# A change to a kernel

A Trainium2 kernel in raw Bass. Each change is traced through the code before it is run; then its result is given, and at the end why.

## The inputs

From the reference program:

~~~python
kernel_name = 'mk_recurrent_d1_jaxref_r8_36e326'
~~~

The reference program's inputs, by name, type and shape:

~~~text
L0_attn_x: float32 [16, 256, 128]
L0_attn_W_in: float32 [3, 128, 128]
L0_attn_b_in: float32 [3, 128]
L0_attn_params_log: float32 [3, 128]
L0_attn_W_mid: float32 [2, 128, 128]
L0_attn_b_mid: float32 [2, 128]
L0_attn_w1_w: float32 [128, 128]
L0_attn_w1_b: float32 [128]
L0_attn_w2_w: float32 [128, 128]
L0_attn_w2_b: float32 [128]
L0_attn_ln_g: float32 [128]
L0_attn_ln_b: float32 [128]
L0_ffn_W1: float32 [8, 128, 512]
L0_ffn_W2: float32 [8, 512, 128]
L0_ffn_Wg: float32 [128, 8]
L0_ffn_bg: float32 [8]
~~~

## The kernel

This version passes the check below. Parts that the changes do not touch are left out, as marked.

~~~python
from contextlib import ExitStack
import concourse.bass as bass
from concourse import mybir
P = 128
F32 = mybir.dt.float32
F32R = mybir.dt.float32r
BF16 = mybir.dt.bfloat16
I32 = mybir.dt.int32
ALU = mybir.AluOpType
ACT = mybir.ActivationFunctionType
AX_X = mybir.AxisListType.X
CH = 4
EPS = 1e-5
TWO_PI = 6.283185307179586
TWO_PI_HI = 6.28125
TWO_PI_LO = TWO_PI - TWO_PI_HI
def lru_moe(nc, x, W_small, columns, rows, W1, W2, Wg, bg, out):
    B, T, D = x.shape
    _, E, H = W1.shape
    NB = B * T // (P * CH)
    NT = NB * CH
    K = T // CH
    HALF = NB // 2
    BPH = B // 2
    COLS = BPH * K
    HC = H // P
    NTILE = NT + E - 1
    NTOK = B * T
    RING = 4
    NBLK = 2 * CH
    RW = D + 4
    XRING, GRING = 8, 8
    NWORD = -(-NTILE // RING)
    ACT_J = CH - 1
    FIRST = 2
    SP_LOADS, ACT_LOADS = (0, 2, 4, 6), (1, 3, 5, 7)
    STD_AFTER = (1, 5, 9)
    PE_GROUPS, DVE_GROUPS = (0, 1, 2, 4, 5, 6), (3, 7)
    WARM = 10
    WARM_FIRST = 16
    WARM_CARRY = 56
    XB = 4
    assert D == P and K * 2 == P and H == 512 and E == 8 and NB == 8
    xs_dram = nc.dram_tensor("sorted_rows", (NTILE * P, RW), F32, kind="Internal").ap()
    gate_dram = nc.dram_tensor("gate_rows", (NTOK, D), F32, kind="Internal").ap()
    ctx = ExitStack()
    with ctx:
        def sb(name, shape, dt=F32):
            return ctx.enter_context(nc.sbuf_tensor(name, shape, dt))
        def sem(name):
            return ctx.enter_context(nc.semaphore(name))
        bank = [ctx.enter_context(nc.psum_tensor(f"bank{i}", [P, 512], F32)) for i in range(8)]
        x_sb = sb("x_sb", [P, NB, CH, D])
        xn = sb("xn", [P, NT, RW])
        x_h = sb("x_h", [P, CH, NB * P], F32R)
        x_l = sb("x_l", [P, CH, NB * P], F32R)
# ... lines 57 to 59 left out
        wg_hl = sb("wg_hl", [P, 2 * E], F32R)
        wg_h, wg_l = wg_hl[:, 0:E], wg_hl[:, E:2 * E]
# ... lines 62 to 65 left out
        w1b_c, w2b_c = cols_sb[:, 8:9], cols_sb[:, 9:10]
        g_row = sb("g_row", [P, D])
        b_row = sb("b_row", [P, D])
        bg_row = sb("bg_row", [P, E])
        ident = sb("ident", [P, P])
        tri = sb("tri", [P, P], BF16)
        ones_b = sb("ones_b", [P, P], BF16)
        neg_half = sb("neg_half", [P, HALF])
        eps_c = sb("eps_c", [P, 1])
        unread = sb("unread", [P, 1])
# ... lines 76 to 81 left out
        pw = sb("pw", [P, 3, 2, CH + 1])
# ... lines 83 to 90 left out
        wT = sb("wT", [P, 2, D])
# ... lines 92 to 100 left out
        mv = sb("mv", [P, NT, 2])
        std = sb("std", [P, NT])
        rstd = sb("rstd", [P, NT])
        nmr = sb("nmr", [P, NT])
# ... lines 105 to 111 left out
        pick = sb("pick", [P, NT])
        cnt = sb("cnt", [P, E])
        cnti = sb("cnti", [P, E], I32)
        slot_f = sb("slot_f", [P, NT])
        slot = sb("slot", [P, NT], I32)
        starts = sb("starts", [P, E - 1])
        tex_f = sb("tex_f", [P, NWORD + 1, RING])
# ... lines 119 to 125 left out
        ones_f = rot[:, 3, 0:E * (NT + 1)]
# ... lines 127 to 144 left out
        early = blk[:, :, :].rearrange("p a b -> p (a b)")
        def part(at, *shape):
            n = 1
            for d in shape:
                n *= d
            names = " ".join("abc"[:len(shape)])
            return early[:, at:at + n].rearrange(f"p ({names}) -> p {names}", **dict(zip("abc", shape)))
        tv = part(0, CH - 1, 2, D)
        tvp = part(768, CH - 1, 2, D)
        wtmp = part(1536, 2, CH, D)
        lg = part(2816, NT, E)
        posm = part(2816, E, NT)
        cand = part(3072, NT, E)
        aug = part(3328, E, NT + 1)
        base = part(3592, E, NT + 1)
        onehot = early[:, 3856:3856 + E * NT // 2].bitcast(BF16).rearrange("p (e n) -> p e n", e=E)
        tcmp = fill[:, :, :].rearrange("p u c -> p (u c)")[:, 0:NTILE * (E - 1)].rearrange("p (t e) -> p t e", e=E - 1)
        m_0 = part(0, D)[:, :]
        x_in = [sem(f"x_in{i}") for i in range(NB)]
        par_in = sem("par_in")
        win_in = sem("win_in")
        wmid_in = sem("wmid_in")
        row_in = sem("row_in")
        up_in = sem("up_in")
        down_in = sem("down_in")
        const_ready = sem("const_ready")
        pool_step = sem("pool_step")
# ... lines 172 to 181 left out
        lam_ready = sem("lam_ready")
# ... lines 183 to 185 left out
        wT_ready = sem("wT_ready")
        tvp_ready = sem("tvp_ready")
# ... lines 188 to 190 left out
        vL_ready = sem("vL_ready")
# ... lines 192 to 201 left out
        rstd0_ready = sem("rstd0_ready")
# ... lines 203 to 208 left out
        xL_ready = sem("xL_ready")
        logits_done = sem("logits_done")
        onehot_ready = sem("onehot_ready")
        count_done = sem("count_done")
        slot_ready = sem("slot_ready")
        tex_ready = sem("tex_ready")
        vin_done = sem("vin_done")
# ... lines 216 to 251 left out
        ps_lg = bank[2]
        ps_rt = bank[3]
# ... lines 254 to 268 left out
        def bk(ap):
            return ap.rearrange("p (b k) -> p b k", k=K)
        def over_b(tab):
            return tab.unsqueeze(1).broadcast_to([P, BPH, K])
        def s_blk(b):
            hf, j = divmod(b, CH)
            return s_sb[:, hf * HALF:(hf + 1) * HALF, j, :]
        def q3(ap):
            return ap.rearrange("p (q d) -> p q d", d=D)
        def experts(eng, m):
            word = eng.value_load(tex[0:1, bass.ds(m, 1)], min_val=0, max_val=E ** 8 - 1)
            return [((word >> (3 * i)) & (E - 1)) * H for i in range(8)]
        block = ctx.enter_context(nc.Block())
        @block.sync
        def _(sp):
            for bb in range(NB):
                sp.dma_start(x_sb[:, bb, :, :], x_dram[bb]).then_inc(x_in[bb], 16)
                if bb == 1:
                    sp.dma_start(wg[:, :], Wg).then_inc(win_in, 16)
            sp.dma_start(w_small[:, 3:7, :], W_small[:, 3:7, :]).then_inc(wmid_in, 16)
            sp.dma_start(bg_row[:, :], bg.rearrange("(a d) -> a d", a=1).broadcast_to([P, E])).then_inc(row_in, 16)
            sp.dma_start(g_row[:, :], rows[0:1, :].broadcast_to([P, D])).then_inc(row_in, 16)
            sp.dma_start(b_row[:, :], rows[1:2, :].broadcast_to([P, D])).then_inc(row_in, 16)
            sp.wait_ge(fill_ready, 1)
            rounds = NTILE // RING
            whole = rounds * RING * P
            for u in range(RING):
                sp.dma_start(xs_dram[0:whole, :].rearrange("(i u p) c -> u p i c", u=RING, p=P)[u],
                             fill[:, u, :].unsqueeze(1).broadcast_to([P, rounds, RW])).then_inc(filled, 16)
            sp.dma_start(xs_dram[whole:NTILE * P, :].rearrange("(u p) c -> p u c", p=P),
                         fill[:, 0:NTILE - rounds * RING, :]).then_inc(filled, 16)
            sp.dma_start(up_w[:, :], up_dram).then_inc(up_in, 16)
            sp.dma_start(down_w[:, :], down_dram).then_inc(down_in, 16)
            sp.wait_ge(sorted_out, 16 * NT)
            sp.wait_ge(carry_ready, 4)
            for t in range(NTILE):
                if t >= XRING:
                    sp.wait_ge(xsT_ready, t - XRING + 1)
                sp.dma_start(xs_in[:, t % XRING, :], xs_dram[t * P:(t + 1) * P, :]).then_inc(xs_ld[t % XRING], 16)
            for r in range(GRING):
                sp.wait_ge(gate_out[r], 16 * ((NTILE - r + GRING - 1) // GRING))
            for bb in SP_LOADS:
                sp.dma_start(gate_in[:, bb, :, :], gate_v[bb]).then_inc(gate_ld[bb], 16)
            for bb in range(NB):
                if bb in PE_GROUPS:
                    sp.wait_ge(pe_sum, PE_GROUPS.index(bb) + 1)
                else:
                    sp.wait_ge(dve_sum, DVE_GROUPS.index(bb) + 1)
                sp.dma_start(out_dram[bb], x_sb[:, bb, :, :]).then_inc(stored, 16)
            sp.wait_ge(stored, 16 * NB)
        @block.gpsimd
        def _(pool):
            G = nc.gpsimd
            count = [0]
            def mark(ins):
                count[0] += 1
                ins.then_inc(pool_step, 1)
            def link(ins):
                mark(ins)
                pool.wait_ge(pool_step, count[0])
            mark(G.memset(ident[:], 0.0))
            mark(G.memset(tri[:], 1.0))
            mark(G.memset(fill[:], 0.0))
            G.memset(neg_half[:], -0.5)
            mark(G.memset(pw[:, :, :, 0:1], 0.0))
            mark(G.memset(tab[:, :, 0:1], 0.0))
            G.memset(eps_c[:], EPS).then_inc(eps_ready, 1)
            for i in range(RING):
                G.memset(eights[:, i:i + 1], float(E ** i))
# ... lines 338 to 348 left out
            G.iota(fill[:, :, D:RW].bitcast(I32), pattern=[[P, RING], [0, RW - D]],
                   base=NTOK, channel_multiplier=1).then_inc(fill_ready, 1)
            G.iota(xn[:, :, D:RW].bitcast(I32), pattern=[[P * CH, NB], [1, CH], [0, RW - D]],
                   base=0, channel_multiplier=CH).then_inc(const_ready, 1)
            mark(G.memset(pw[:, 1, :, 0:1], 1.0))
            mark(G.memset(tab[:, 1, 0:1], 1.0))
            for bb in range(2):
                n = slice(bb * CH, (bb + 1) * CH)
                pool.wait_ge(stat_ready, bb + 1)
                mark(G.tensor_scalar(std[:, n], mv[:, n, 1], EPS, None, ALU.add))
                link(G.tensor_scalar(nmr[:, n], mv[:, n, 0], -1.0, None, ALU.mult))
                link(G.tensor_tensor(rstd[:, n], std[:, n], neg_half[:], ALU.pow))
                G.tensor_tensor(nmr[:, n], nmr[:, n], rstd[:, n], ALU.mult).then_inc(rstd0_ready, 1)
            def normalise(bb):
                if bb >= 2:
                    pool.wait_ge(rstd_ready, bb // 2)
                for j in range(ACT_J, CH):
                    n = bb * CH + j
                    last = G.tensor_scalar(xn[:, n, 0:D], x_sb[:, bb, j, :], mv[:, n, 0:1], rstd[:, n:n + 1],
                                           ALU.subtract, ALU.mult)
                last.then_inc(xnp_ready, 1)
            def extend(powers, tmp, n):
                shape = list(powers[:, 1:3, ..., 0:n + 1].shape)
                re = powers[:, 1:2, ..., n:n + 1].broadcast_to(shape)
                im = powers[:, 2:3, ..., n:n + 1].broadcast_to(shape)
                a, b = tmp
                mark(G.tensor_tensor(a, powers[:, 1:3, ..., 0:n + 1], re, ALU.mult))
                link(G.tensor_tensor(b, powers[:, 0:2, ..., 0:n + 1], im, ALU.mult))
                link(G.tensor_tensor(powers[:, 1:3, ..., n:2 * n + 1], a, b, ALU.add))
                link(G.tensor_scalar(powers[:, 0, ..., n:2 * n + 1], powers[:, 2, ..., n:2 * n + 1], -1.0, None,
                                     ALU.mult))
            def extend_pw(n):
                extend(pw, [pwt[:, i, :, 0:2 * (n + 1)].rearrange("p a (c l) -> p a c l", c=2) for i in range(2)], n)
            pool.wait_ge(cs_ready, 1)
            link(G.tensor_scalar(pw[:, 1:3, 1, 1], pw[:, 1:3, 0, 1], mag[:, 0:1], None, ALU.mult))
            link(G.tensor_scalar(pw[:, 0, :, 1], pw[:, 2, :, 1], -1.0, None, ALU.mult))
            extend_pw(1)
            normalise(0)
            extend_pw(2)
            normalise(1)
            G.tensor_scalar(glam[:, :, :], pw[:, :, 1, :], pexp[:, 2:3], None, ALU.mult).then_inc(lam_ready, 1)
            normalise(2)
            pool.wait_ge(wT_ready, 1)
            for l in range(1, CH):
                G.tensor_scalar(tvp[:, l - 1, 0, :], wT[:, 1, :], pw[:, 2, 1, l:l + 1], None, ALU.mult)
                last = G.tensor_scalar(tvp[:, l - 1, 1, :], wT[:, 1, :], pw[:, 1, 1, l:l + 1], None, ALU.mult)
                if l == CH - 1:
                    last.then_inc(tvp_ready, 1)
                normalise(l + 2)
            for bb in range(CH + 2, NB):
                normalise(bb)
            pool.wait_ge(wmid_in, 16)
            G.tensor_scalar(gw[:, 0, :], wm[:, 0, :], pexp[:, 2:3], None, ALU.mult)
            mark(G.tensor_scalar(gw[:, 1, :], wm[:, 1, :], pexp[:, 2:3], -1.0, ALU.mult, ALU.mult))
            mark(G.tensor_scalar(lamt[:, 0, :, :], pw[:, 1:3, 1, 0:CH], bin_c[:, 0:1], None, ALU.mult))
            link(G.tensor_scalar(lamt[:, 1, :, :], pw[:, 0:2, 1, 0:CH], bin_c[:, 1:2], None, ALU.mult))
            mark(G.tensor_tensor(lamb[:, :, :], lamt[:, 0, :, :], lamt[:, 1, :, :], ALU.add))
            pool.wait_ge(pool_step, count[0])
            G.tensor_tensor(lamt[:, 0, :, 0:2], lamb[:, :, 0:2], lamb[:, :, 2:4], ALU.add).then_inc(gw_ready, 1)
            pool.wait_ge(gw_ready, 1)
            mark(G.tensor_tensor(vbias[:, 0:2], lamt[:, 0, :, 0], lamt[:, 0, :, 1], ALU.add))
            link(G.tensor_copy(tab[:, :, 1], pw[:, :, 0, CH]))
# ... lines 411 to 414 left out
            for hf in range(2):
                mark(G.memset(carry[hf].rearrange("p c (b k) -> p (c b) k", k=K)[:, :, 0:1], 0.0))
            pool.wait_ge(decay_ready, 1)
            mark(G.memset(bk(decay)[:, :, 0:1], 0.0))
            link(G.tensor_tensor(bm[:], bmid_c[:, 0:1], bmid_c[:, 1:2], ALU.subtract))
# ... lines 420 to 425 left out
            def inverse_std(pair):
                n = slice(2 * pair * HALF, 2 * (pair + 1) * HALF)
                pool.wait_ge(fstat_ready, 2 * pair + 2)
                link(G.tensor_scalar(fveps[:, n], fmv[:, n, 1], EPS, None, ALU.add))
                G.tensor_tensor(frstd[:, n], fveps[:, n], neg_half[:, 0:1].broadcast_to([P, 2 * HALF]),
                                ALU.pow).then_inc(frstd_ready, 2)
# ... lines 432 to 440 left out
        def _(act):
            S = nc.scalar
# ... lines 443 to 454 left out
            S.activation(pw[:, 1:3, 0, 1], ang[:, 4:6], ACT.Sin).then_inc(cs_ready, 1)
            def deviation(pair):
                act.wait_ge(stat_ready, 2 * pair + 2)
                n = slice(2 * pair * CH, 2 * (pair + 1) * CH)
                S.activation(std[:, n], mv[:, n, 1], ACT.Sqrt, bias=eps_c[:, 0:1]).then_inc(std_ready, 1)
            def normalise(bb):
                if bb < 2:
                    act.wait_ge(rstd0_ready, bb + 1)
                else:
                    act.wait_ge(rstd_ready, bb // 2)
                for j in range(ACT_J):
                    n = bb * CH + j
                    last = S.activation(xn[:, n, 0:D], x_sb[:, bb, j, :], ACT.Identity,
                                        bias=nmr[:, n:n + 1], scale=rstd[:, n:n + 1])
                last.then_inc(xn_ready, 1)
            def upper_x(bb):
                act.wait_ge(xT_done, bb + 1)
                S.copy(x_h[:, :, bb * P:(bb + 1) * P],
                       ps_x[bb % XB][:, :].rearrange("p (j c) -> p j c", j=CH)).then_inc(xH_ready, 1)
            act.wait_ge(eps_ready, 1)
            for bb in range(NB):
                normalise(bb)
                if bb % 2 and bb + 1 < NB:
                    deviation(bb // 2 + 1)
                if bb:
                    upper_x(bb - 1)
            upper_x(NB - 1)
            act.wait_ge(vT_done, 1)
            S.copy(v_h[:, 0, :, :], wi[:, 0:2, :])
            S.copy(v_h[:, 1:3, :, :], ps_vT[0][:, :])
            S.copy(v_h[:, 3, :, :], ps_vT[1][:, 0:2 * D]).then_inc(vH_ready, 1)
            act.wait_ge(lam_ready, 1)
            S.mul(decay, pw[:, 1, 1, 0:1].broadcast_to([P, COLS]), mag[:, 1:2]).then_inc(decay_ready, 1)
            act.wait_ge(row_in, 16 * 3)
            S.mul(g_row[:], g_row[:], 0.5).then_inc(row_ready, 1)
            S.mul(b_row[:], b_row[:], 0.5).then_inc(row_ready, 1)
            act.wait_ge(wmid_in, 16)
            for l in range(1, CH + 1):
                S.mul(wtmp[:, 0, l - 1, :], wm[:, 1, :], glam[:, 2, l:l + 1])
                last = S.mul(wtmp[:, 1, l - 1, :], wm[:, 1, :], glam[:, 1, l:l + 1])
            last.then_inc(wtmp_ready, 1)
            act.wait_ge(m0_ready, 1)
            S.copy(m_h[:, 0, :], m_0)
            S.copy(m_h[:, 1:CH, :], ps_m[:, D:CH * D]).then_inc(mH_ready, 1)
            def load_table(func):
                S.activation(unread[:], eps_c[:], func)
            def evict_o(b):
                act.wait_ge(o_done, b + 1)
                if b >= 4:
                    act.wait_ge(y_ready, b - 3)
                S.activation(outT[:, b % 4, :], ps_o[b % 4][:, :], ACT.Identity,
                             bias=obias[:, b % CH:b % CH + 1]).then_inc(outT_ready, 1)
            def gelu(k):
                act.wait_ge(w1_done, k + 1)
                if k == 0:
                    act.wait_ge(bc_ready, CH)
                if k >= 2:
                    act.wait_ge(w2_done, k - 1)
                S.activation(g1[:, k % 2, :], ps_1[k][:, :], ACT.Gelu, bias=w1b_c[:, 0:1]).then_inc(g1_ready, 1)
            def evict_y(k):
                act.wait_ge(yT_done, k + 1)
                S.copy(s_blk(k), q3(ps_y[k % 2][:, :])).then_inc(ytok_ready, 1)
            def upper_carry(c):
                act.wait_ge(carry_ready, 3 + c)
                S.copy(carry_h[:, c, :], carry[1][:, c, :]).then_inc(carryH_ready, 1)
# ... lines 520 to 542 left out
            def expert_weights(t, e):
                if t >= 2:
                    act.wait_ge(up_done, t - 1)
                S.copy(up_t[:, t % 2, :], up_w[:, bass.ds(e, H)]).then_inc(upw_ready, 1)
# ... lines 547 to 578 left out
        def _(dve):
            V = nc.vector
            count = [0]
            def mark(ins):
                count[0] += 1
                ins.then_inc(dve_step, 1)
            def settle():
                dve.wait_ge(dve_step, count[0])
            def link(ins):
                mark(ins)
                settle()
            def lower(dst, whole, upper):
                return V.tensor_tensor(dst, whole, upper.bitcast(F32), ALU.subtract)
            def stats(bb):
                dve.wait_ge(x_in[bb], 16)
                for j in range(CH):
                    mark(V.bn_stats(st[:, bb * CH + j, :], x_sb[:, bb, j, :]))
                settle()
                for j in range(CH):
                    last = V.bn_aggr(mv[:, bb * CH + j, :], st[:, bb * CH + j, :])
                last.then_inc(stat_ready, 1)
            def lower_x(bb):
                dve.wait_ge(xH_ready, bb + 1)
                lower(x_l[:, :, bb * P:(bb + 1) * P], ps_x[bb % XB][:, :].rearrange("p (j c) -> p j c", j=CH),
                      x_h[:, :, bb * P:(bb + 1) * P]).then_inc(xL_ready, 1)
            def inverse_std(pair):
                dve.wait_ge(std_ready, pair)
                n = slice(2 * pair * CH, 2 * (pair + 1) * CH)
                link(V.reciprocal(rstd[:, n], std[:, n]))
                V.scalar_tensor_tensor(out=nmr[:, n], in0=mv[:, n, 0], scalar=-1.0, in1=rstd[:, n],
                                       op0=ALU.mult, op1=ALU.mult).then_inc(rstd_ready, 1)
# ... lines 610 to 624 left out
            dve.wait_ge(wgH_ready, 1)
            lower(wg_l, wg[:], wg_h).then_inc(wgL_ready, 1)
            stats(4)
            inverse_std(1)
# ... lines 629 to 632 left out
            inverse_std(2)
            stats(7)
            lower_x(2)
            inverse_std(3)
            lower_x(3)
            dve.wait_ge(tvp_ready, 1)
            for l in range(1, CH):
                V.scalar_tensor_tensor(out=tv[:, l - 1, 0, :], in0=wT[:, 0, :], scalar=pw[:, 1, 1, l:l + 1],
                                       in1=tvp[:, l - 1, 0, :], op0=ALU.mult, op1=ALU.subtract)
                last = V.scalar_tensor_tensor(out=tv[:, l - 1, 1, :], in0=wT[:, 0, :], scalar=pw[:, 2, 1, l:l + 1],
                                              in1=tvp[:, l - 1, 1, :], op0=ALU.mult, op1=ALU.add)
            last.then_inc(tv_ready, 1)
            for bb in range(4, NB):
                lower_x(bb)
            dve.wait_ge(vH_ready, 1)
            lower(v_l[:, 0, :, :], wi[:, 0:2, :], v_h[:, 0, :, :])
            lower(v_l[:, 1:3, :, :], ps_vT[0][:, :], v_h[:, 1:3, :, :])
            lower(v_l[:, 3, :, :], ps_vT[1][:, 0:2 * D], v_h[:, 3, :, :]).then_inc(vL_ready, 1)
            dve.wait_ge(logits_done, 1)
            dve.wait_ge(row_in, 16 * 3)
            dve.wait_ge(const_ready, 1)
            parts = ps_lg[:, :].rearrange("p (n a e) -> p n a e", a=2, e=E)
            link(V.tensor_tensor(lg, parts[:, :, 0, :], bg_row[:].unsqueeze(1).broadcast_to([P, NT, E]), ALU.add))
            link(V.tensor_tensor(lg, lg, parts[:, :, 1, :], ALU.add))
            link(V.tensor_reduce(top[:], lg, AX_X, ALU.max))
            link(V.tensor_tensor(cand, lg, top[:].unsqueeze(2).broadcast_to([P, NT, E]), ALU.is_equal))
            link(V.tensor_tensor(cand, cand, e_minus[:].unsqueeze(1).broadcast_to([P, NT, E]), ALU.mult))
            link(V.tensor_reduce(pick[:], cand, AX_X, ALU.min))
            V.tensor_tensor(onehot, pick[:].unsqueeze(1).broadcast_to([P, E, NT]),
                            e_minus[:].unsqueeze(2).broadcast_to([P, E, NT]), ALU.is_equal).then_inc(onehot_ready, 1)
            dve.wait_ge(m_done, 1)
            V.tensor_tensor(m_0, ps_m[:, 0:D], wi[:, 2, :], ALU.add).then_inc(m0_ready, 1)
            dve.wait_ge(count_done, 1)
            before = ps_rt[:, 0:E * NT].rearrange("p (e n) -> p e n", e=E)
            link(V.tensor_copy(aug[:, :, 1:NT + 1], ps_rt[:, E * NT:2 * E * NT].rearrange("p (e n) -> p e n", e=E)))
            link(V.tensor_reduce(cnt[:], aug[:, :, 1:NT + 1], AX_X, ALU.add))
            link(V.tensor_scalar(cnti[:], cnt[:], float(P - 1), None, ALU.add))
            link(V.tensor_scalar(cnti[:], cnti[:], 7, 7, ALU.logical_shift_right, ALU.logical_shift_left))
            mark(V.memset(aug[:, 0, 0:1], 0.0))
            link(V.tensor_tensor(aug[:, 1:E, 0], cnti[:, 0:E - 1], cnt[:, 0:E - 1], ALU.subtract))
            link(V.tensor_tensor_scan(base.rearrange("p e n -> p (e n)"), ones_f,
                                      aug.rearrange("p e n -> p (e n)"), 0.0, ALU.mult, ALU.add))
            link(V.tensor_tensor(posm, before, base[:, :, 0:NT], ALU.add))
            link(V.tensor_tensor(posm, posm, onehot, ALU.mult))
            link(V.tensor_reduce(slot_f[:], posm.rearrange("p e n -> p n e"), AX_X, ALU.add))
            V.tensor_copy(starts[:], base[:, 1:E, 0])
            V.tensor_copy(slot[:], slot_f[:]).then_inc(slot_ready, 1)
            def rotate(hf):
                vr, vi = ps_v[hf]
                br, bi = vbias[:, 0:1], vbias[:, 1:2]
                dve.wait_ge(vin_done, 2 * hf + 2)
                if hf:
                    dve.wait_ge(carry_ready, 2 * hf)
                for dst, src, b, tb in ((ra, vr, br, cosk), (rb, vi, bi, sink), (rc, vi, bi, cosk), (rd, vr, br, sink)):
                    last = V.scalar_tensor_tensor(out=bk(dst), in0=bk(src[:]), scalar=b, in1=over_b(tb),
                                                  op0=ALU.add, op1=ALU.mult)
                last.then_inc(rot_ready, 1)
            def scan(hf):
                dve.wait_ge(rot_ready, hf + 1)
                mark(V.tensor_tensor(ra, ra, rb, ALU.add))
                link(V.tensor_tensor(rc, rc, rd, ALU.subtract))
                mark(V.tensor_tensor_scan(rb, decay, ra, 0.0, ALU.mult, ALU.add))
                mark(V.tensor_tensor_scan(rd, decay, rc, 0.0, ALU.mult, ALU.add))
            def rotate_back_products(hf, c):
                tab_r, tab_i = ((cosk, sink), (sink, cosk))[c]
                settle()
                if c:
                    dve.wait_ge(carry_ready, 2 * hf + 1)
                mark(V.tensor_tensor(bk(ra), bk(rb), over_b(tab_r), ALU.mult))
                mark(V.tensor_tensor(bk(rc), bk(rd), over_b(tab_i), ALU.mult))
            def rotate_back_sum(hf, c):
                settle()
                V.tensor_tensor(bk(carry[hf][:, c, :])[:, :, 1:K], bk(ra)[:, :, 0:K - 1],
                                bk(rc)[:, :, 0:K - 1], (ALU.subtract, ALU.add)[c]).then_inc(carry_ready, 1)
            def rotate_back(hf, c):
                rotate_back_products(hf, c)
                rotate_back_sum(hf, c)
# ... lines 710 to 717 left out
            def carry_weights(l):
                dve.wait_ge(wtmp_ready, 1)
                V.scalar_tensor_tensor(out=b_w[:, l - 1, :], in0=wm[:, 0, :], scalar=glam[:, 1, l:l + 1],
                                       in1=wtmp[:, 0, l - 1, :], op0=ALU.mult, op1=ALU.subtract)
                V.scalar_tensor_tensor(out=c_w[:, l - 1, :], in0=wm[:, 0, :], scalar=glam[:, 0, l:l + 1],
                                       in1=wtmp[:, 1, l - 1, :], op0=ALU.mult, op1=ALU.subtract).then_inc(bc_ready, 1)
            def block_sum(k):
                dve.wait_ge(w2_done, k + 1)
                if k >= 2:
                    dve.wait_ge(yT_done, k - 1)
                V.scalar_tensor_tensor(out=yT[:, k % 2, :], in0=ps_2[k][:, :], scalar=w2b_c[:, 0:1],
                                       in1=outT[:, k % 4, :], op0=ALU.add, op1=ALU.add).then_inc(y_ready, 1)
            def block_stats(k):
                dve.wait_ge(ytok_ready, k + 1)
                for q in range(HALF):
                    mark(V.bn_stats(fst[:, k * HALF + q, :], s_blk(k)[:, q, :]))
                settle()
                for q in range(HALF):
                    fin = V.bn_aggr(fmv[:, k * HALF + q, :], fst[:, k * HALF + q, :])
                fin.then_inc(fstat_ready, 1)
            def affine(k, q):
                n = k * HALF + q
                dve.wait_ge(row_ready, 2)
                dve.wait_ge(frstd_ready, k + 1)
                link(V.scalar_tensor_tensor(out=s_blk(k)[:, q, :], in0=s_blk(k)[:, q, :], scalar=fmv[:, n, 0:1],
                                            in1=g_row[:], op0=ALU.subtract, op1=ALU.mult))
                last = V.scalar_tensor_tensor(out=s_blk(k)[:, q, :], in0=s_blk(k)[:, q, :], scalar=frstd[:, n:n + 1],
                                              in1=b_row[:], op0=ALU.mult, op1=ALU.add)
                if q == HALF - 1:
                    last.then_inc(affine_ready, 1)
            def lower_carry(c):
                dve.wait_ge(carryH_ready, c + 1)
                lower(carry_l[:, c, :], carry[1][:, c, :], carry_h[:, c, :]).then_inc(carryL_ready, 1)
            def expert_table():
                dve.wait_ge(filled, 16 * (RING + 1))
                dve.wait_ge(const_ready, 1)
                link(V.tensor_tensor(tcmp, tile_at[:].unsqueeze(2).broadcast_to([P, NTILE, E - 1]),
                                     starts[:].unsqueeze(1).broadcast_to([P, NTILE, E - 1]), ALU.is_ge))
                link(V.tensor_reduce(tex_f[:].rearrange("p m i -> p (m i)")[:, 0:NTILE], tcmp, AX_X, ALU.add))
                link(V.tensor_tensor(tex_f[:], tex_f[:], eights[:].unsqueeze(1).broadcast_to([P, NWORD + 1, RING]),
                                     ALU.mult))
                link(V.tensor_reduce(tex_r[:], tex_f[:], AX_X, ALU.add))
                V.scalar_tensor_tensor(out=tex[:], in0=tex_r[:, 1:NWORD + 1, 0], scalar=float(E ** RING),
                                       in1=tex_r[:, 0:NWORD, 0], op0=ALU.mult, op1=ALU.add).then_inc(tex_ready, 1)
            def copy_xs(t):
                dve.wait_ge(xsT_done, t + 1)
                V.tensor_copy(xsT[:, t % 2, :], ps_xs[t % 2][:, 0:P])
                V.tensor_copy(token[:, t:t + 1], xs_in[:, t % XRING, D:D + 1].bitcast(I32)).then_inc(xsT_ready, 1)
            def silu2(t):
                dve.wait_ge(th_ready, t + 1)
                if t >= GRING:
                    dve.wait_ge(gate_out[t % GRING], 16 * (t // GRING))
                V.scalar_tensor_tensor(out=gate[:, t % GRING, :], in0=th[:, t % 2, :], scalar=1.0,
                                       in1=ps_dn[t % 2][:, 0:D], op0=ALU.add, op1=ALU.mult).then_inc(gate_ready, 1)
# ... lines 772 to 821 left out
        def _(pe):
            mm, tr = nc.tensor.matmul, nc.tensor.transpose
            def mm3(dst, a_h, a_l, b_h, b_l, start, stop):
                mm(dst, a_h, b_h, start=start, stop=False)
                mm(dst, a_h, b_l, start=False, stop=False)
                return mm(dst, a_l, b_h, start=False, stop=stop)
# ... lines 828 to 831 left out
            def logits(bb):
                pe.wait_ge(xL_ready, bb + 1)
                for j in range(CH):
                    n = bb * CH + j
                    tok = slice(bb * P, (bb + 1) * P)
                    dst = ps_lg[:, 2 * n * E:2 * (n + 1) * E]
                    mm(dst, x_h[:, j, tok], wg_hl[:, :], start=True, stop=False)
                    last = mm(dst[:, 0:E], x_l[:, j, tok], wg_h, start=False, stop=True)
                return last
            def busy(n, dst):
                for _ in range(n):
                    mm(dst[:, 0:P], ones_b[:], ones_b[:], start=True, stop=True)
            pe.wait_ge(wgL_ready, 1)
            for bb in range(NB):
                busy(WARM_FIRST if bb == 0 else WARM, ps_rt)
                pe.wait_ge(xn_ready, bb + 1)
                pe.wait_ge(xnp_ready, bb + 1)
                if bb >= XB:
                    pe.wait_ge(xL_ready, bb - XB + 1)
                for j in range(CH):
                    last = tr(ps_x[bb % XB][:, j * P:(j + 1) * P], xn[:, bb * CH + j, 0:D], ident[:])
                last.then_inc(xT_done, 1)
                if bb == NB - 1:
                    pe.wait_ge(tv_ready, 1)
                    for i in range(2 * (CH - 1)):
                        l, c = divmod(i, 2)
                        v = tr(ps_vT[i // 4][:, (i % 4) * D:(i % 4 + 1) * D], tv[:, l, c, :], ident[:])
                    v.then_inc(vT_done, 1)
                if bb >= 3:
                    logits(bb - 3)
            logits(NB - 3)
            logits(NB - 2)
            logits(NB - 1).then_inc(logits_done, 1)
            pe.wait_ge(vL_ready, 1)
            def chunk_sums(hf, c, steps=range(CH)):
                cols = slice(hf * COLS, (hf + 1) * COLS)
                for i in steps:
                    l = CH - 1 - i
                    last = mm3(ps_v[hf][c][:, :], v_h[:, l, c, :], v_l[:, l, c, :], x_h[:, i, cols], x_l[:, i, cols],
                               start=(i == 0), stop=(i == CH - 1))
                if i == CH - 1:
                    last.then_inc(vin_done, 1)
            chunk_sums(0, 0, range(FIRST))
            pe.wait_ge(gw_ready, 1)
            for l in range(CH):
                w = wT[:, :, :] if l == 0 else tv[:, l - 1, :, :]
                mm(ps_m[:, l * D:(l + 1) * D], w[:, 0, :], gw[:, 0, :], start=True, stop=False)
                mm(ps_m[:, l * D:(l + 1) * D], w[:, 1, :], gw[:, 1, :], start=False, stop=True)
            mm(ps_mb[:, 0:CH], gw[:, 0, :], lamb[:, 0, :], start=True, stop=False)
            mm(ps_mb[:, 0:CH], gw[:, 1, :], lamb[:, 1, :], start=False, stop=True).then_inc(m_done, 1)
            pe.wait_ge(onehot_ready, 1)
            hot = onehot.rearrange("p e n -> p (e n)")
            mm(ps_rt[:, 0:E * NT], tri[:], hot, start=True, stop=True)
            mm(ps_rt[:, E * NT:2 * E * NT], ones_b[:], hot, start=True, stop=True).then_inc(count_done, 1)
            chunk_sums(0, 0, range(FIRST, CH))
            chunk_sums(0, 1)
            chunk_sums(1, 0)
            chunk_sums(1, 1)
            pe.wait_ge(mL_ready, 1)
            def inputs(b):
                hf, j = divmod(b, CH)
                cols = slice(hf * COLS, (hf + 1) * COLS)
                if b == CH - 1:
                    pe.wait_ge(slot_ready, 1)
                if b >= 4:
                    pe.wait_ge(outT_ready, b - 3)
                for i in range(j + 1):
                    mm3(ps_o[b % 4][:, :], m_h[:, j - i, :], m_l[:, j - i, :], x_h[:, i, cols], x_l[:, i, cols],
                        start=(i == 0), stop=False)
# ... lines 901 to 914 left out
            def w1(k):
                pe.wait_ge(outT_ready, k + 1)
                if k == 0:
                    pe.wait_ge(rot_ready, 1)
                if 0 < k < NBLK - 1:
                    pe.wait_ge(g1_ready, k)
                mm(ps_1[k][:, :], w1s, outT[:, k % 4, :], start=True, stop=True).then_inc(w1_done, 1)
            def w2(k):
                pe.wait_ge(g1_ready, k + 1)
                if 0 < k < NBLK - 1:
                    pe.wait_ge(y_ready, k)
                mm(ps_2[k][:, :], w2s, g1[:, k % 2, :], start=True, stop=True).then_inc(w2_done, 1)
            def rows_y(k):
                pe.wait_ge(y_ready, k + 1)
                if k == 0:
                    pe.wait_ge(rot_ready, 2)
                if k >= 2:
                    pe.wait_ge(ytok_ready, k - 1)
                for q in range(HALF):
                    fin = tr(ps_y[k % 2][:, q * P:(q + 1) * P], yT[:, k % 2, q * P:(q + 1) * P], ident[:])
                fin.then_inc(yT_done, 1)
# ... lines 936 to 972 left out
            def transpose_x(t):
                r = t % XRING
                pe.wait_ge(xs_ld[r], 16 * (t // XRING + 1))
                if t < 2:
                    pe.wait_ge(outT_ready, NBLK)
                tr(ps_xs[t % 2][:, 0:P], xs_in[:, r, 0:D], ident[:]).then_inc(xsT_done, 1)
            def up(t):
                pe.wait_ge(xsT_ready, t + 1)
                pe.wait_ge(upw_ready, t + 1)
                if t < 2:
                    pe.wait_ge(g1_ready, NBLK)
                else:
                    pe.wait_ge(hT_ready, t - 1)
                for c in range(HC):
                    last = mm(ps_up[t % 2][:, c * P:(c + 1) * P], up_t[:, t % 2, c * P:(c + 1) * P], xsT[:, t % 2, :],
                              start=True, stop=True)
                last.then_inc(up_done, 1)
            def down(t, e):
                dst = ps_dn[t % 2][:, 0:D]
                pe.wait_ge(hT_ready, t + 1)
                if t < 2:
                    pe.wait_ge(down_in, 16)
                    pe.wait_ge(y_ready, NBLK)
                else:
                    pe.wait_ge(gate_ready, t - 1)
                for c in range(HC):
                    last = mm(dst, hT[:, t % RING, c * P:(c + 1) * P], down_w[:, bass.ds(e + c * D, D)],
                              start=(c == 0), stop=(c == HC - 1))
                last.then_inc(down_done, 1)
# ... lines 1002 to 1024 left out
def kernel(L0_attn_x, L0_attn_W_in, L0_attn_b_in, L0_attn_params_log, L0_attn_W_mid, L0_attn_b_mid,
# ... lines 1026 to 1030 left out
    E, H, D = L0_ffn_W2.shape
# ... lines 1032 to 1045 left out
    for name, value in laid_out.items():
        a = np.ascontiguousarray(value)
        arrays[f"{name}_dram"] = a
        args.append(nc.dram_tensor(f"{name}_dram", a.shape, mybir.dt.from_np(a.dtype), kind="ExternalInput").ap())
    out = nc.dram_tensor("out_dram", L0_attn_x.shape, F32, kind="ExternalOutput").ap()
# ... lines 1051 to 1054 left out
~~~

## The check

Each version is built for the chip and then run in the instruction-level simulator with its race detector on. The run must end, and the outputs must be finite and agree with the reference within bounds. A version can fail by a data race, a semaphore race, a deadlock, NaN or inf, wrong values, a read of memory that it has not written, or a refusal by the build. The simulator fills memory that was never written with NaN and refuses most reads of bytes that still belong to an earlier tile.

## Change 1, to the kernel above

~~~diff
--- before.py
+++ after.py
@@ -31,7 +31,7 @@
     RW = D + 4
     XRING, GRING = 8, 8
     NWORD = -(-NTILE // RING)
-    ACT_J = CH - 1
+    ACT_J = CH // 2
     FIRST = 2
     SP_LOADS, ACT_LOADS = (0, 2, 4, 6), (1, 3, 5, 7)
     STD_AFTER = (1, 5, 9)
@@ -66,7 +66,8 @@
         w1b_c, w2b_c = cols_sb[:, 8:9], cols_sb[:, 9:10]
         g_row = sb("g_row", [P, D])
         b_row = sb("b_row", [P, D])
-        bg_row = sb("bg_row", [P, E])
+        bias_row = sb("bias_row", [1, 2 * E])
+        ones_row = sb("ones_row", [1, P])
         ident = sb("ident", [P, P])
         tri = sb("tri", [P, P], BF16)
         ones_b = sb("ones_b", [P, P], BF16)
@@ -112,6 +113,8 @@
         pick = sb("pick", [P, NT])
         cnt = sb("cnt", [P, E])
         cnti = sb("cnti", [P, E], I32)
+        pads = sb("pads", [P, E + 1])
+        shift = sb("shift", [P, E])
         slot_f = sb("slot_f", [P, NT])
         slot = sb("slot", [P, NT], I32)
         starts = sb("starts", [P, E - 1])
@@ -155,8 +158,8 @@
         lg = part(2816, NT, E)
         posm = part(2816, E, NT)
         cand = part(3072, NT, E)
-        aug = part(3328, E, NT + 1)
-        base = part(3592, E, NT + 1)
+        prefix = early[:, 3328:3328 + (E * NT + 8) // 2].bitcast(BF16)[:, 0:E * NT + 1]
+        base = part(3592, 1, 16)
         onehot = early[:, 3856:3856 + E * NT // 2].bitcast(BF16).rearrange("p (e n) -> p e n", e=E)
         tcmp = fill[:, :, :].rearrange("p u c -> p (u c)")[:, 0:NTILE * (E - 1)].rearrange("p (t e) -> p t e", e=E - 1)
         m_0 = part(0, D)[:, :]
@@ -165,6 +168,7 @@
         win_in = sem("win_in")
         wmid_in = sem("wmid_in")
         row_in = sem("row_in")
+        bias_in = sem("bias_in")
         up_in = sem("up_in")
         down_in = sem("down_in")
         const_ready = sem("const_ready")
@@ -209,6 +213,8 @@
         xL_ready = sem("xL_ready")
         logits_done = sem("logits_done")
         onehot_ready = sem("onehot_ready")
+        prefix_ready = sem("prefix_ready")
+        total_done = sem("total_done")
         count_done = sem("count_done")
         slot_ready = sem("slot_ready")
         tex_ready = sem("tex_ready")
@@ -285,8 +291,9 @@
                 sp.dma_start(x_sb[:, bb, :, :], x_dram[bb]).then_inc(x_in[bb], 16)
                 if bb == 1:
                     sp.dma_start(wg[:, :], Wg).then_inc(win_in, 16)
+                if bb == 3:
+                    sp.dma_start(bias_row[:, 0:E], bg.rearrange("(a d) -> a d", a=1)).then_inc(bias_in, 16)
             sp.dma_start(w_small[:, 3:7, :], W_small[:, 3:7, :]).then_inc(wmid_in, 16)
-            sp.dma_start(bg_row[:, :], bg.rearrange("(a d) -> a d", a=1).broadcast_to([P, E])).then_inc(row_in, 16)
             sp.dma_start(g_row[:, :], rows[0:1, :].broadcast_to([P, D])).then_inc(row_in, 16)
             sp.dma_start(b_row[:, :], rows[1:2, :].broadcast_to([P, D])).then_inc(row_in, 16)
             sp.wait_ge(fill_ready, 1)
@@ -328,6 +335,10 @@
                 pool.wait_ge(pool_step, count[0])
             mark(G.memset(ident[:], 0.0))
             mark(G.memset(tri[:], 1.0))
+            G.memset(bias_row[:, E:2 * E], 0.0)
+            G.memset(ones_row[:], 1.0)
+            G.memset(prefix[:, 0:1], 0.0)
+            G.memset(pads[:, 0:1], 0.0)
             mark(G.memset(fill[:], 0.0))
             G.memset(neg_half[:], -0.5)
             mark(G.memset(pw[:, :, :, 0:1], 0.0))
@@ -352,7 +363,7 @@
                    base=0, channel_multiplier=CH).then_inc(const_ready, 1)
             mark(G.memset(pw[:, 1, :, 0:1], 1.0))
             mark(G.memset(tab[:, 1, 0:1], 1.0))
-            for bb in range(2):
+            def first_std(bb):
                 n = slice(bb * CH, (bb + 1) * CH)
                 pool.wait_ge(stat_ready, bb + 1)
                 mark(G.tensor_scalar(std[:, n], mv[:, n, 1], EPS, None, ALU.add))
@@ -360,12 +371,14 @@
                 link(G.tensor_tensor(rstd[:, n], std[:, n], neg_half[:], ALU.pow))
                 G.tensor_tensor(nmr[:, n], nmr[:, n], rstd[:, n], ALU.mult).then_inc(rstd0_ready, 1)
             def normalise(bb):
-                if bb >= 2:
+                if bb < 2:
+                    pool.wait_ge(rstd0_ready, bb + 1)
+                else:
                     pool.wait_ge(rstd_ready, bb // 2)
                 for j in range(ACT_J, CH):
                     n = bb * CH + j
-                    last = G.tensor_scalar(xn[:, n, 0:D], x_sb[:, bb, j, :], mv[:, n, 0:1], rstd[:, n:n + 1],
-                                           ALU.subtract, ALU.mult)
+                    last = G.tensor_scalar(xn[:, n, 0:D], x_sb[:, bb, j, :], rstd[:, n:n + 1], nmr[:, n:n + 1],
+                                           ALU.mult, ALU.add)
                 last.then_inc(xnp_ready, 1)
             def extend(powers, tmp, n):
                 shape = list(powers[:, 1:3, ..., 0:n + 1].shape)
@@ -379,23 +392,18 @@
                                      ALU.mult))
             def extend_pw(n):
                 extend(pw, [pwt[:, i, :, 0:2 * (n + 1)].rearrange("p a (c l) -> p a c l", c=2) for i in range(2)], n)
+            first_std(0)
+            normalise(0)
+            first_std(1)
+            normalise(1)
+            normalise(2)
             pool.wait_ge(cs_ready, 1)
             link(G.tensor_scalar(pw[:, 1:3, 1, 1], pw[:, 1:3, 0, 1], mag[:, 0:1], None, ALU.mult))
             link(G.tensor_scalar(pw[:, 0, :, 1], pw[:, 2, :, 1], -1.0, None, ALU.mult))
             extend_pw(1)
-            normalise(0)
             extend_pw(2)
-            normalise(1)
             G.tensor_scalar(glam[:, :, :], pw[:, :, 1, :], pexp[:, 2:3], None, ALU.mult).then_inc(lam_ready, 1)
-            normalise(2)
-            pool.wait_ge(wT_ready, 1)
-            for l in range(1, CH):
-                G.tensor_scalar(tvp[:, l - 1, 0, :], wT[:, 1, :], pw[:, 2, 1, l:l + 1], None, ALU.mult)
-                last = G.tensor_scalar(tvp[:, l - 1, 1, :], wT[:, 1, :], pw[:, 1, 1, l:l + 1], None, ALU.mult)
-                if l == CH - 1:
-                    last.then_inc(tvp_ready, 1)
-                normalise(l + 2)
-            for bb in range(CH + 2, NB):
+            for bb in range(3, NB):
                 normalise(bb)
             pool.wait_ge(wmid_in, 16)
             G.tensor_scalar(gw[:, 0, :], wm[:, 0, :], pexp[:, 2:3], None, ALU.mult)
@@ -471,21 +479,41 @@
                 act.wait_ge(xT_done, bb + 1)
                 S.copy(x_h[:, :, bb * P:(bb + 1) * P],
                        ps_x[bb % XB][:, :].rearrange("p (j c) -> p j c", j=CH)).then_inc(xH_ready, 1)
+            def cross_terms():
+                act.wait_ge(lam_ready, 1)
+                for l in range(1, CH):
+                    S.mul(tvp[:, l - 1, 0, :], wT[:, 1, :], pw[:, 2, 1, l:l + 1])
+                    last = S.mul(tvp[:, l - 1, 1, :], wT[:, 1, :], pw[:, 1, 1, l:l + 1])
+                last.then_inc(tvp_ready, 1)
             act.wait_ge(eps_ready, 1)
-            for bb in range(NB):
-                normalise(bb)
-                if bb % 2 and bb + 1 < NB:
-                    deviation(bb // 2 + 1)
-                if bb:
-                    upper_x(bb - 1)
-            upper_x(NB - 1)
+            normalise(0)
+            S.activation(unread[:], eps_c[:], ACT.Sqrt)
+            deviation(1)
+            normalise(1)
+            upper_x(0)
+            normalise(2)
+            upper_x(1)
+            deviation(2)
+            normalise(3)
+            upper_x(2)
+            cross_terms()
+            normalise(4)
+            upper_x(3)
+            deviation(3)
+            normalise(5)
+            upper_x(4)
+            normalise(6)
+            upper_x(5)
+            normalise(7)
             act.wait_ge(vT_done, 1)
             S.copy(v_h[:, 0, :, :], wi[:, 0:2, :])
             S.copy(v_h[:, 1:3, :, :], ps_vT[0][:, :])
             S.copy(v_h[:, 3, :, :], ps_vT[1][:, 0:2 * D]).then_inc(vH_ready, 1)
+            upper_x(6)
+            upper_x(7)
             act.wait_ge(lam_ready, 1)
             S.mul(decay, pw[:, 1, 1, 0:1].broadcast_to([P, COLS]), mag[:, 1:2]).then_inc(decay_ready, 1)
-            act.wait_ge(row_in, 16 * 3)
+            act.wait_ge(row_in, 16 * 2)
             S.mul(g_row[:], g_row[:], 0.5).then_inc(row_ready, 1)
             S.mul(b_row[:], b_row[:], 0.5).then_inc(row_ready, 1)
             act.wait_ge(wmid_in, 16)
@@ -633,8 +661,6 @@
             inverse_std(2)
             stats(7)
             lower_x(2)
-            inverse_std(3)
-            lower_x(3)
             dve.wait_ge(tvp_ready, 1)
             for l in range(1, CH):
                 V.scalar_tensor_tensor(out=tv[:, l - 1, 0, :], in0=wT[:, 0, :], scalar=pw[:, 1, 1, l:l + 1],
@@ -642,41 +668,46 @@
                 last = V.scalar_tensor_tensor(out=tv[:, l - 1, 1, :], in0=wT[:, 0, :], scalar=pw[:, 2, 1, l:l + 1],
                                               in1=tvp[:, l - 1, 1, :], op0=ALU.mult, op1=ALU.add)
             last.then_inc(tv_ready, 1)
-            for bb in range(4, NB):
-                lower_x(bb)
+            inverse_std(3)
+            lower_x(3)
+            lower_x(4)
+            lower_x(5)
             dve.wait_ge(vH_ready, 1)
             lower(v_l[:, 0, :, :], wi[:, 0:2, :], v_h[:, 0, :, :])
             lower(v_l[:, 1:3, :, :], ps_vT[0][:, :], v_h[:, 1:3, :, :])
             lower(v_l[:, 3, :, :], ps_vT[1][:, 0:2 * D], v_h[:, 3, :, :]).then_inc(vL_ready, 1)
+            lower_x(6)
+            lower_x(7)
             dve.wait_ge(logits_done, 1)
-            dve.wait_ge(row_in, 16 * 3)
             dve.wait_ge(const_ready, 1)
             parts = ps_lg[:, :].rearrange("p (n a e) -> p n a e", a=2, e=E)
-            link(V.tensor_tensor(lg, parts[:, :, 0, :], bg_row[:].unsqueeze(1).broadcast_to([P, NT, E]), ALU.add))
-            link(V.tensor_tensor(lg, lg, parts[:, :, 1, :], ALU.add))
+            link(V.tensor_tensor(lg, parts[:, :, 0, :], parts[:, :, 1, :], ALU.add))
             link(V.tensor_reduce(top[:], lg, AX_X, ALU.max))
             link(V.tensor_tensor(cand, lg, top[:].unsqueeze(2).broadcast_to([P, NT, E]), ALU.is_equal))
             link(V.tensor_tensor(cand, cand, e_minus[:].unsqueeze(1).broadcast_to([P, NT, E]), ALU.mult))
             link(V.tensor_reduce(pick[:], cand, AX_X, ALU.min))
             V.tensor_tensor(onehot, pick[:].unsqueeze(1).broadcast_to([P, E, NT]),
                             e_minus[:].unsqueeze(2).broadcast_to([P, E, NT]), ALU.is_equal).then_inc(onehot_ready, 1)
+            dve.wait_ge(onehot_ready, 1)
+            V.tensor_tensor_scan(prefix[:, 1:E * NT + 1], ones_f[:, 0:E * NT], onehot.rearrange("p e n -> p (e n)"), 0.0,
+                                 ALU.mult, ALU.add).then_inc(prefix_ready, 1)
+            dve.wait_ge(total_done, 1)
+            total = ps_rt[:, E * NT:E * NT + E + 1]
+            before = ps_rt[:, 0:E * NT].rearrange("p (e n) -> p e n", e=E)
+            link(V.tensor_copy(base[:, 0, 0:E + 1], total))
+            link(V.tensor_tensor(cnt[:], base[:, 0, 1:E + 1], base[:, 0, 0:E], ALU.subtract))
+            link(V.tensor_scalar(cnti[:], cnt[:], float(P - 1), None, ALU.add))
+            link(V.tensor_scalar(cnti[:], cnti[:], 7, 7, ALU.logical_shift_right, ALU.logical_shift_left))
+            link(V.tensor_tensor(pads[:, 1:E + 1], cnti[:], cnt[:], ALU.subtract))
+            link(V.tensor_tensor_scan(shift[:], ones_f[:, 0:E], pads[:, 0:E], 0.0, ALU.mult, ALU.add))
+            dve.wait_ge(count_done, 1)
+            link(V.tensor_tensor(posm, before, shift[:].unsqueeze(2).broadcast_to([P, E, NT]), ALU.add))
+            link(V.tensor_tensor(posm, posm, onehot, ALU.mult))
+            link(V.tensor_reduce(slot_f[:], posm.rearrange("p e n -> p n e"), AX_X, ALU.add))
+            V.tensor_tensor(starts[:], base[:, 0, 1:E], shift[:, 1:E], ALU.add)
+            V.tensor_copy(slot[:], slot_f[:]).then_inc(slot_ready, 1)
             dve.wait_ge(m_done, 1)
             V.tensor_tensor(m_0, ps_m[:, 0:D], wi[:, 2, :], ALU.add).then_inc(m0_ready, 1)
-            dve.wait_ge(count_done, 1)
-            before = ps_rt[:, 0:E * NT].rearrange("p (e n) -> p e n", e=E)
-            link(V.tensor_copy(aug[:, :, 1:NT + 1], ps_rt[:, E * NT:2 * E * NT].rearrange("p (e n) -> p e n", e=E)))
-            link(V.tensor_reduce(cnt[:], aug[:, :, 1:NT + 1], AX_X, ALU.add))
-            link(V.tensor_scalar(cnti[:], cnt[:], float(P - 1), None, ALU.add))
-            link(V.tensor_scalar(cnti[:], cnti[:], 7, 7, ALU.logical_shift_right, ALU.logical_shift_left))
-            mark(V.memset(aug[:, 0, 0:1], 0.0))
-            link(V.tensor_tensor(aug[:, 1:E, 0], cnti[:, 0:E - 1], cnt[:, 0:E - 1], ALU.subtract))
-            link(V.tensor_tensor_scan(base.rearrange("p e n -> p (e n)"), ones_f,
-                                      aug.rearrange("p e n -> p (e n)"), 0.0, ALU.mult, ALU.add))
-            link(V.tensor_tensor(posm, before, base[:, :, 0:NT], ALU.add))
-            link(V.tensor_tensor(posm, posm, onehot, ALU.mult))
-            link(V.tensor_reduce(slot_f[:], posm.rearrange("p e n -> p n e"), AX_X, ALU.add))
-            V.tensor_copy(starts[:], base[:, 1:E, 0])
-            V.tensor_copy(slot[:], slot_f[:]).then_inc(slot_ready, 1)
             def rotate(hf):
                 vr, vi = ps_v[hf]
                 br, bi = vbias[:, 0:1], vbias[:, 1:2]
@@ -835,13 +866,16 @@
                     n = bb * CH + j
                     tok = slice(bb * P, (bb + 1) * P)
                     dst = ps_lg[:, 2 * n * E:2 * (n + 1) * E]
-                    mm(dst, x_h[:, j, tok], wg_hl[:, :], start=True, stop=False)
-                    last = mm(dst[:, 0:E], x_l[:, j, tok], wg_h, start=False, stop=True)
+                    mm(dst, x_h[:, j, tok], wg_hl[:, :], start=False, stop=False)
+                    last = mm(dst[:, 0:E], x_l[:, j, tok], wg_h, start=False, stop=(n == NT - 1))
                 return last
             def busy(n, dst):
                 for _ in range(n):
                     mm(dst[:, 0:P], ones_b[:], ones_b[:], start=True, stop=True)
             pe.wait_ge(wgL_ready, 1)
+            pe.wait_ge(bias_in, 16)
+            mm(ps_lg[:, :], ones_row[:, :], bias_row[:, :].unsqueeze(1).broadcast_to([1, NT, 2 * E]),
+               start=True, stop=False)
             for bb in range(NB):
                 busy(WARM_FIRST if bb == 0 else WARM, ps_rt)
                 pe.wait_ge(xn_ready, bb + 1)
@@ -851,18 +885,14 @@
                 for j in range(CH):
                     last = tr(ps_x[bb % XB][:, j * P:(j + 1) * P], xn[:, bb * CH + j, 0:D], ident[:])
                 last.then_inc(xT_done, 1)
-                if bb == NB - 1:
+                if bb == NB - 2:
                     pe.wait_ge(tv_ready, 1)
                     for i in range(2 * (CH - 1)):
                         l, c = divmod(i, 2)
                         v = tr(ps_vT[i // 4][:, (i % 4) * D:(i % 4 + 1) * D], tv[:, l, c, :], ident[:])
                     v.then_inc(vT_done, 1)
-                if bb >= 3:
-                    logits(bb - 3)
-            logits(NB - 3)
-            logits(NB - 2)
-            logits(NB - 1).then_inc(logits_done, 1)
-            pe.wait_ge(vL_ready, 1)
+                if bb >= 2:
+                    logits(bb - 2)
             def chunk_sums(hf, c, steps=range(CH)):
                 cols = slice(hf * COLS, (hf + 1) * COLS)
                 for i in steps:
@@ -871,7 +901,12 @@
                                start=(i == 0), stop=(i == CH - 1))
                 if i == CH - 1:
                     last.then_inc(vin_done, 1)
+            pe.wait_ge(vL_ready, 1)
             chunk_sums(0, 0, range(FIRST))
+            logits(NB - 2)
+            chunk_sums(0, 0, range(FIRST, CH))
+            logits(NB - 1).then_inc(logits_done, 1)
+            chunk_sums(0, 1, range(FIRST))
             pe.wait_ge(gw_ready, 1)
             for l in range(CH):
                 w = wT[:, :, :] if l == 0 else tv[:, l - 1, :, :]
@@ -879,12 +914,13 @@
                 mm(ps_m[:, l * D:(l + 1) * D], w[:, 1, :], gw[:, 1, :], start=False, stop=True)
             mm(ps_mb[:, 0:CH], gw[:, 0, :], lamb[:, 0, :], start=True, stop=False)
             mm(ps_mb[:, 0:CH], gw[:, 1, :], lamb[:, 1, :], start=False, stop=True).then_inc(m_done, 1)
-            pe.wait_ge(onehot_ready, 1)
+            pe.wait_ge(prefix_ready, 1)
             hot = onehot.rearrange("p e n -> p (e n)")
-            mm(ps_rt[:, 0:E * NT], tri[:], hot, start=True, stop=True)
-            mm(ps_rt[:, E * NT:2 * E * NT], ones_b[:], hot, start=True, stop=True).then_inc(count_done, 1)
-            chunk_sums(0, 0, range(FIRST, CH))
-            chunk_sums(0, 1)
+            mm(ps_rt[:, E * NT:E * NT + E + 1], ones_b[:], prefix[:, 0:E * NT + 1:NT], start=True,
+               stop=True).then_inc(total_done, 1)
+            mm(ps_rt[:, 0:E * NT], tri[:], hot, start=True, stop=False)
+            mm(ps_rt[:, 0:E * NT], ones_b[:], prefix[:, 0:E * NT], start=False, stop=True).then_inc(count_done, 1)
+            chunk_sums(0, 1, range(FIRST, CH))
             chunk_sums(1, 0)
             chunk_sums(1, 1)
             pe.wait_ge(mL_ready, 1)
~~~

### Trace

1. Hunks in diff order.
 - `ACT_J` goes 3 to 2, so Pool normalises slices 2 and 3.
 - `bg_row` becomes `bias_row` [1,16] and `ones_row` [1,128]. `pads` and `shift` are new.
 - `aug` becomes the bf16 `prefix`, and `base` shrinks to [P,1,16].
 - New semaphores are `bias_in`, `prefix_ready` and `total_done`.
 - The bias DMA moves to `bias_in`, so `row_in` totals 32.
 - Pool adds four memsets, reorders its normalise calls, and drops `tvp`.
 - ACT takes `tvp` in `cross_terms`, and its order is unrolled.
 - DVE reorders `inverse_std(3)`, the `lower_x` calls and `v_l`. The routing arithmetic is rewritten.
 - PE seeds `ps_lg` with the bias, accumulates logits with `start=False`, moves the vT transposes to bb=6, and splits the work on `ps_rt` (bank 3).

2. Sizes: NT=32, E=8, K=64, COLS=512. `prefix` covers early floats 3328..3459, `base` 3592..3607 and `onehot` 3856..3983; `cand` ends at 3328 and `lg` at 3072. There is no overlap. `prefix[:, 0:257:32]` has nine elements, and `ps_rt[:, 256:265]` takes nine columns.

3. Does the bias seed work? `ps_lg[:, :]` is 512 fp32 columns, one bank, from K=1 with a [1,32,16] broadcast. `start=True` sets the bits on every column, and each logits matmul then adds. Warm-up matmuls go to bank 3 and do not clear bank 2's bits. `bias_row[:, 8:16]` is zero, so the bias enters once. DMA completion is covered by `pe.wait_ge(bias_in, 16)`.

4. Are the Pool memsets of `bias_row` and `ones_row` ordered before that matmul? In the visible text PE has only `wgL_ready` and `bias_in`. `wgL_ready` follows `wgH_ready`, whose producer is left out, as is the write of `ones_b`. This stays open and is not counted.

5. Does the reordering deadlock?
 - First trips: Pool `first_std(0)` needs stat_ready 1, and ACT `normalise(0)` needs rstd0_ready 1. ACT `deviation(1)` needs stat_ready 4, giving std_ready 1. DVE `inverse_std(1)` gives rstd_ready 1, which frees block 2 on both engines. Pool then reaches `lam_ready`.
 - Middle: ACT `cross_terms` runs after `upper_x(2)` and gives `tvp_ready`. DVE writes `tv`. ACT `deviation(3)` follows `upper_x(3)`, and DVE `inverse_std(3)` gives rstd_ready 3, which frees blocks 6 and 7.
 - Late: PE bb=6 waits for xL_ready 3, met by `lower_x(2)`, then for `tv_ready`. `logits(4)` needs xL_ready 5. PE bb=7 needs xL_ready 4, and `logits(5)` needs 6. All precede DVE's wait on `vH_ready`.
 - Last: ACT `upper_x(6)` and `upper_x(7)` follow vH, then DVE lowers both and PE finishes its logits. No cycle appears.

6. Removed wait: Pool's `wait_ge(wT_ready, 1)` goes, and ACT now reads `wT`. The writer of `wT` is left out. No verdict follows from the visible text.

7. `vL_ready` now precedes `lower_x(6)` and `lower_x(7)`, which read `ps_x[2]` and `ps_x[3]`, while PE starts `ps_v[0][0]`. The bank assignment is left out, so whether they alias is not shown. Inputs are safe: columns 0..511 are blocks 0..3, already lowered.

8. Is the new routing arithmetic right? Per-partition prefixes reach at most 32, exact in bf16. Summed over partitions through `ones_b`, `total[e]` is the number of tokens of experts below e. `cnt` is the difference. `pads[e+1]` is the padding of expert e, and the scan over `pads[0:8]` gives the padding before e. `before` adds the strict count over lower partitions to the prefix over earlier columns. `starts` is `base[1:8] + shift[1:8]`. The values match the old formula.

9. New operand pair: `V.tensor_tensor(lg, parts[:, :, 0, :], parts[:, :, 1, :], ALU.add)`. Both inputs are in `ps_lg`, which is PSUM. The old pair of adds had one PSUM input each. The Trainium skill's PSUM page says VectorE may take at most one PSUM tensor input and that a second is read as zeros with no error. On the chip the `x_h * wg_l` term would be lost and close routing choices could change. Whether the builder refuses it or the simulator models it is not shown, so it is a real fault with an uncertain way of showing.

10. Bank 3 during routing. PE issues
 `mm(ps_rt[:, E * NT:E * NT + E + 1], ..., stop=True).then_inc(total_done, 1)`
 and then at once
 `mm(ps_rt[:, 0:E * NT], tri[:], hot, start=True, stop=False)` and the `ones_b` matmul. No wait stands between them. DVE does `dve.wait_ge(total_done, 1)` and then `V.tensor_copy(base[:, 0, 0:E + 1], total)`. With total_done=1, DVE reads columns 256..264 while PE writes columns 0..255, all within one 2 KiB bank and all four quadrants.

11. Could something order them? `count_done` is waited for only after `shift`. PE waits on nothing from DVE between its `prefix_ready` wait and these matmuls. The columns are disjoint and `start=True` clears only bits, so the data would survive as bytes. The Trainium skill's PSUM page, however, says disjoint columns of one bank and quadrant still collide between TensorE and VectorE, and tells authors to guard by bank. In the old code the first read of `ps_rt` came after `count_done`, behind both matmuls. The split removed that protection.

12. Remaining places: `row_in` counts 32 against `16 * 2` on ACT, provided W_in's load does not use it; the old total of 48 held three row loads. `onehot_ready` is now waited for only by DVE. In Pool's `normalise`, multiply by `rstd` and add `nmr` is the same function, and `rstd_ready` follows the `nmr` write.

13. Weighing: step 10 is visible and unordered on every schedule, and the matmuls follow the signalling one immediately. Step 9 is the rival and would come first if the build enforces it. The forecast is a PSUM bank conflict on `ps_rt` between DVE's copy of `total` and PE's `tri` matmul.

Verdict before the run: it fails with a data race (chance of passing: 32 in 100).

### Result

The version was refused by the build.

~~~text
AssertionError: tensor_tensor: in0 and in1 cannot both be in PSUM; an instruction reads at most one non-scalar input from PSUM (copy one to SBUF first)
  line 1087, in kernel: lru_moe(nc, *args, out)
  line 606, in lru_moe: @block.vector
  line 684, in _: link(V.tensor_tensor(lg, parts[:, :, 0, :], parts[:, :, 1, :], ALU.add))
~~~

## Trying a fix

Step 9 named this operand pair: `in0` and `in1` of the add into `lg` are `parts[:, :, 0, :]` and `parts[:, :, 1, :]`, both views of `ps_lg`, and the build enforces the limit of one at line 684. A repair has to bring one half through SBUF; the other printed adds need no change.

~~~diff
--- before.py
+++ after.py
@@ -682,5 +682,6 @@
             dve.wait_ge(const_ready, 1)
             parts = ps_lg[:, :].rearrange("p (n a e) -> p n a e", a=2, e=E)
-            link(V.tensor_tensor(lg, parts[:, :, 0, :], parts[:, :, 1, :], ALU.add))
+            link(V.tensor_copy(lg, parts[:, :, 0, :]))
+            link(V.tensor_tensor(lg, lg, parts[:, :, 1, :], ALU.add))
             link(V.tensor_reduce(top[:], lg, AX_X, ALU.max))
             link(V.tensor_tensor(cand, lg, top[:].unsqueeze(2).broadcast_to([P, NT, E]), ALU.is_equal))
~~~

Each patched instruction has one PSUM input, and `link` settles the copy before the add reads `lg`. The bias is already in `ps_lg`, so the sum is unchanged, and `lg` takes no new space. The refusal may have hidden two faults: the bank shared after `total_done` (step 10), and the unproved order of the Pool memsets of `ones_row` and `bias_row` before the seed matmul (step 4). They keep the forecast near even. Chance of passing: 56 in 100.

The patched version failed with a data race.

~~~text
PsumBankConflict: PSUM bank conflict (core 0): DVE READ(bank3) and the earlier PE WRITE(bank3) both use PSUM bank 3, partitions 0-31, and nothing orders them: the earlier instruction is PE instruction #222 and engine DVE is only synchronized with PE instructions through #220. Two engines may not access one 2048-byte PSUM bank within the same 32-partition quadrant at the same time, reads included and whether or not their bytes overlap (here partitions 0-127 on PE and 0-127 on DVE): the bank is one single-ported RAM per partition and the hardware does not arbitrate. On trn2 the NEFF runs to completion and NRT reports TRAINIUM_NC_ERROR_TYPE_PSUM_COLLISION (NRT_EXEC_COMPLETED_WITH_ERR, code 1004), a colliding read can return corrupted data and a colliding Activation or DVE write is mostly dropped; measured for every pairing of a PE write, an Activation read or write and a DVE read or write in one block, clean across quadrants and across banks. Order the two with a semaphore wait, or put them on different banks. (neuron-cc's scheduler fences such pairs, in a pass concourse does not run; T
~~~

### A second try, on top of the first

The run shows that the first try's cause was right: the two-PSUM refusal is gone, and the bank fault of step 10, which it hid, now shows. DVE's read in bank 3 is known to follow PE only through #220, while #222 also writes bank 3. Likely #220 is the matmul behind `total_done`; `tri` and `prefix` follow it as #221 and #222. The split signal releases `V.tensor_copy(base[:, 0, 0:E + 1], total)` while both still write `ps_rt`. Disjoint columns do not help within one bank. The repair has to put DVE's first read of `ps_rt` behind the last of the three matmuls. `count_done` marks it, so the wait moves up and `total_done` goes. A PE wait for the copy would need another semaphore. The tail of the message is cut.

~~~diff
--- before.py
+++ after.py
@@ -215,5 +215,4 @@
         onehot_ready = sem("onehot_ready")
         prefix_ready = sem("prefix_ready")
-        total_done = sem("total_done")
         count_done = sem("count_done")
         slot_ready = sem("slot_ready")
@@ -693,5 +692,5 @@
             V.tensor_tensor_scan(prefix[:, 1:E * NT + 1], ones_f[:, 0:E * NT], onehot.rearrange("p e n -> p (e n)"), 0.0,
                                  ALU.mult, ALU.add).then_inc(prefix_ready, 1)
-            dve.wait_ge(total_done, 1)
+            dve.wait_ge(count_done, 1)
             total = ps_rt[:, E * NT:E * NT + E + 1]
             before = ps_rt[:, 0:E * NT].rearrange("p (e n) -> p e n", e=E)
@@ -702,5 +701,4 @@
             link(V.tensor_tensor(pads[:, 1:E + 1], cnti[:], cnt[:], ALU.subtract))
             link(V.tensor_tensor_scan(shift[:], ones_f[:, 0:E], pads[:, 0:E], 0.0, ALU.mult, ALU.add))
-            dve.wait_ge(count_done, 1)
             link(V.tensor_tensor(posm, before, shift[:].unsqueeze(2).broadcast_to([P, E, NT]), ALU.add))
             link(V.tensor_tensor(posm, posm, onehot, ALU.mult))
@@ -919,5 +917,5 @@
             hot = onehot.rearrange("p e n -> p (e n)")
             mm(ps_rt[:, E * NT:E * NT + E + 1], ones_b[:], prefix[:, 0:E * NT + 1:NT], start=True,
-               stop=True).then_inc(total_done, 1)
+               stop=True)
             mm(ps_rt[:, 0:E * NT], tri[:], hot, start=True, stop=False)
             mm(ps_rt[:, 0:E * NT], ones_b[:], prefix[:, 0:E * NT], start=False, stop=True).then_inc(count_done, 1)
~~~

PE completes its matmuls in order, so `count_done` covers the totals and both accumulating matmuls before DVE reads either region. `start=True` on `tri` clears bits but leaves the totals' data. PE waits for nothing from DVE between `prefix_ready` and `count_done`, so no deadlock arises. Later PE writes that reuse bank 3 likely sit behind `slot_ready`, as before. The remaining risk is a later fault, or the memset order of step 4. Chance of passing: 85 in 100.

The patched version passed the check.

The run confirms both repairs together: no refusal and no bank conflict remain. The patched version was not run on a chip. The last patch cures the conflict and gives up the early read of `total`: the copy and the padding arithmetic now follow all three matmuls. "would need another semaphore" is false, since DVE's `link` already increments `dve_step`. "The repair has to put DVE's first read of `ps_rt` behind the last of the three matmuls" is therefore also too strict: a PE wait for the copy, before the `tri` matmul, would order the pair too, and so would totals in a bank that the two engines do not share at that time. In the first try, "A repair has to bring one half through SBUF" is too strict as well: one `tensor_reduce` over a view of `ps_lg` that puts the two halves innermost has a single PSUM input. Naming #220 and placing later bank 3 writes behind `slot_ready` were guesses at left-out lines.

## Why change 1 failed

Operand rule: one VectorE instruction takes at most one non-scalar tensor from PSUM; the build and the Trainium skill's PSUM page both say so. Before the change, the SBUF tensors `bg_row` and then `lg` were the partners of the two halves of `ps_lg`.

Bank rule: two engines may not use one bank within one 32-partition quadrant at the same time, whichever columns they touch. Before the change, the single `count_done` wait kept DVE out of `ps_rt` until both routing matmuls had finished.

On a chip. The build refuses this version, so no program exists and nothing reaches a chip.

The trace in hindsight. Step 9 found the refused line and its rule, then closed on "Whether the builder refuses it or the simulator models it is not shown". Step 13 ranked it below the bank conflict. The check runs only a kernel that has been built, and both operands were visibly views of `ps_lg`. A breach of a stated operand rule can be met before any run-time race, so it deserved the first rank.

Steps 10 and 11 hold as well. The conflict they describe appeared as soon as the add was repaired, so the forecast named a real second fault and not the first message. The patched version reads `total` only after `count_done`. The order left open in step 4 drew no message in the passing run.

To carry over. When an edit merges VectorE adds or drops an SBUF operand, trace each remaining tensor input to its allocation; two in PSUM break an operand rule that this build enforces, ahead of any race in the simulator.
